# Four-layer graph network with relational and attention layers over 64 graphs

A Trainium2 kernel in raw Bass, and a series of changes to it. Each change is traced through the code, then its result is given.

The kernel holds 64 graphs of 128 nodes by 128 features in the SBUF tensor `X` and passes them through four layers in batches of `G` = 4 graphs. Each engine has its own unrolled instruction stream: the Tensor engine forms projections, scores and transposes in eight PSUM banks, the Vector engine takes maxima and statistics, the Scalar engine takes exponentials and copies out of PSUM, and Pool subtracts maxima and normalises. In layer 3 one call `layer3(t)` per engine, here a step, works on different stages of graphs `t` down to `t - 6`, and of batches before and after them. Most buffers alternate between slots by batch or graph. Named semaphores count finished graphs or batches, and `wait_ge` or `need` holds an engine until the count it needs is reached.

## The inputs

The reference program's inputs, by name, type and shape:

~~~text
x: float32 [64, 128, 128]
adj: int32 [64, 128, 128]
nodemask: float32 [64, 128]
L0_gnn_W_fwd: float32 [128, 128]
L0_gnn_W_bwd: float32 [128, 128]
L0_gnn_W_loop: float32 [128, 128]
L0_gnn_Wg_fwd: float32 [128, 128]
L0_gnn_Wg_bwd: float32 [128, 128]
L0_gnn_Wg_loop: float32 [128, 128]
L0_gnn_b_fwd: float32 [39, 128]
L0_gnn_b_bwd: float32 [39, 128]
L0_gnn_b_loop: float32 [1, 128]
L0_gnn_bg_fwd: float32 [39, 128]
L0_gnn_bg_bwd: float32 [39, 128]
L0_gnn_bg_loop: float32 [1, 128]
L1_gnn_W: float32 [128, 128]
L1_gnn_a_1: float32 [128, 1]
L1_gnn_a_2: float32 [128, 1]
L1_gnn_a_12: float32 [128, 128]
L1_gnn_W_1: float32 [128, 128]
L1_gnn_W_2: float32 [128, 128]
L2_gnn_Wq: float32 [128, 128]
L2_gnn_bq: float32 [128]
L2_gnn_Wk: float32 [128, 128]
L2_gnn_bk: float32 [128]
L2_gnn_Wv: float32 [128, 128]
L2_gnn_bv: float32 [128]
L2_gnn_Wo: float32 [128, 128]
L2_gnn_bo: float32 [128]
L3_gnn_W: float32 [128, 128]
L3_gnn_a: float32 [32]
~~~

## The kernel

This version passes the check below. Parts that the changes do not touch are left out, as marked.

~~~python
from contextlib import ExitStack
import concourse.bass as bass
from concourse import mybir
F32 = mybir.dt.float32
BF16 = mybir.dt.bfloat16
I32 = mybir.dt.int32
ALU = mybir.AluOpType
ACT = mybir.ActivationFunctionType
AX = mybir.AxisListType
GRAPHS, N, D = 64, 128, 128
LAYERS = 4
G = 4
BATCHES = GRAPHS // G
W = G * D
HEADS = 8
HD = D // HEADS
HP = 32
HQ = 4
ALPHA = 0.2
EPS = 1e-5
MASKED = -1e30
LOWEST = -3e38
REL_LAST = 40
RELS = REL_LAST - 1
def need(eng, sem, value):
    if not isinstance(value, int) or value > 0:
        eng.wait_ge(sem, value)
def need_or(eng, sem, value, before, count):
    if isinstance(value, int) and value <= 0:
        eng.wait_ge(before, count)
    else:
        eng.wait_ge(sem, value)
AHEAD, BEHIND = 4, 14
LAP, EARLY = 6, 2
def graph(t):
    return 0 <= t < GRAPHS
def real(b):
    return not isinstance(b, int) or 0 <= b < BATCHES
def every_batch(eng, body, before=False, after=0):
    for b in range(-1 if before else 0, BATCHES + after):
        body(b, b % 2, b // 2)
def later_layers(layer1, layer2, layer3):
    for t in range(BATCHES + 1):
        layer1(t)
    for t in range(-4, 0):
        layer2(t)
    for t in range(3):
        layer1(BATCHES + 1 + t)
        layer2(t)
    two_layers(layer2, layer3)
# ... lines 51 to 56 left out
def build(nc, t, out):
    ctx = ExitStack()
    with ctx:
        def sb(name, shape, dt=F32):
            return ctx.enter_context(nc.sbuf_tensor(name, shape, dt))
        sems = {}
        def sem(name):
            if name not in sems:
                sems[name] = ctx.enter_context(nc.semaphore(name))
            return sems[name]
        quad = ctx.enter_context(nc.psum_tensor("quad", [128, 2048], F32))
        pair = [quad[:, i * 1024:i * 1024 + 1024] for i in range(2)]
        pair += [ctx.enter_context(nc.psum_tensor(f"pair{i}", [128, 1024], F32))[:] for i in range(2, 4)]
        bank = [pair[i // 2][:, i % 2 * 512:i % 2 * 512 + 512] for i in range(8)]
        def cols(i, n=D):
            return slice(i * n, i * n + n)
        identf = sb("identf", [128, 128])
        identb = sb("identb", [128, 128], BF16)
        center = sb("center", [128, 128])
        headmask = sb("headmask", [128, HEADS])
        sel1 = sb("sel1", [128, HEADS * 128], BF16)
        sel2 = sb("sel2", [128, HEADS * 128], BF16)
        neghalf = sb("neghalf", [128, G])
        NAT = ["L0_gnn_W_loop", "L0_gnn_Wg_loop", "L1_gnn_W", "L1_gnn_a_12", "L2_gnn_Wq", "L2_gnn_Wk",
               "L2_gnn_Wv", "L2_gnn_Wo", "L3_gnn_W", "L0_gnn_W_fwd", "L0_gnn_Wg_fwd", "L0_gnn_W_bwd",
               "L0_gnn_Wg_bwd"]
        nat_all = sb("nat_all", [128, len(NAT) * 128])
        nat = {n: nat_all[:, cols(i)] for i, n in enumerate(NAT)}
        hg_w = {k: sb(f"hg_w_{k}", [128, 2 * D]) for k in ("loop", "fwd", "bwd")}
        hg_bias = sb("hg_bias", [128, 2 * D])
# ... lines 87 to 115 left out
        X = sb("X", [128, GRAPHS * D])
# ... lines 117 to 121 left out
        flag = sb("flag", [1, 1], I32)
        gx = sb("gx", [128, D])[:]
        xg = sb("xg", [128, D])
        xT = [sb(f"xT{s}", [128, W]) for s in range(2)]
        yb = [sb(f"yb{s}", [128, W]) for s in range(4)]
        bn = [sb(f"bn{s}", [128, G * 6]) for s in range(2)]
        mv = [sb(f"mv{s}", [128, G * 3]) for s in range(2)]
        ln = [sb(f"ln{s}", [128, 2 * G]) for s in range(2)]
        loopm = [sb(f"loopm{s}", [128, W]) for s in range(2)]
        hg = [sb(f"hg{s}", [128, 2 * W]) for s in range(2)]
        vals = [sb(f"vals{s}", [128, W]) for s in range(2)]
        work = [sb(f"work{s}", [128, 2 * W]) for s in range(2)]
        uT = [hg[s][:, 0:W] for s in range(2)]
        y2 = [hg[s][:, W:2 * W] for s in range(2)]
# ... lines 136 to 163 left out
        def v3(ap, a):
            return ap.rearrange("p (a c) -> p a c", a=a)
        def x_of(b):
            return X[:, bass.ts(b, W)]
        def adj_of(b):
            return adj[:, bass.ts(b, W)]
        def heads_of(mask, b, g):
            return mask[:, bass.ts(G * b + g, N)].unsqueeze(1).broadcast_to([128, HQ, N])
        def terms_of(b):
            return mask1[:, bass.ts(b % 2, (G - 1) * HEADS * N)]
        def y_of(L, b):
            return yb[(b + 2) % 4 if L == 3 else b % 2]
        def z_of(g, n):
            return bank[6 + g // 2][:, g % 2 * (D + 1):g % 2 * (D + 1) + n]
        def first_k(b):
            return bank[1] if b < 0 else bank[7]
        def first_q(b):
            return bank[5] if b < 0 else bank[7]
        def rows_of(t):
            return RING3[t % 5]
        def pv_bank(g):
            return bank[6] if g < GRAPHS - 1 else bank[4]
        def proj(t):
            return bank[0] if t < 0 else bank[6]
        def out_bank(b):
            return bank[5] if b == BATCHES - 2 else bank[6]
        prep = []
        def add(dst, lhsT, rhs=None, after=-1):
            prep.append((dst, lhsT, rhs, after))
            return len(prep) - 1
# ... lines 194 to 216 left out
        def prep_bank(i):
            return bank[(1, 2, 6, 7)[i % 4]]
        def prep_copies(eng, copy, steps):
            for i in steps:
                dst = prep[i][0]
                eng.wait_ge(sem("prep_mm"), i + 1)
                copy(dst, prep_bank(i)[:, 0:dst.shape[-1]]).then_inc(sem("prep"), 1)
# ... lines 224 to 242 left out
        STEPS = GRAPHS * (RELS + 1)
        def read_flag(eng):
            eng.wait_ge(sem("flag_set"), 1)
            return eng.value_load(flag[0:1, 0:1], min_val=0, max_val=1)
        def if_general(eng, value, body):
            with eng.If(value > 0):
                eng.wait_ge(sem("L0_norm_done"), BATCHES)
                body(eng)
                eng.wait_ge(sem("G_again"), 16 * BATCHES)
# ... lines 252 to 267 left out
                def load(i, g, loop, r):
                    need(sp, sem("G_sum"), i)
                    sp.dma_start(gx, t["x"][bass.ds(g, 1)].rearrange("g n d -> (g n) d")).then_inc(sem("G_x"), 16)
                    sp.dma_start(ga, t["adj"][bass.ds(g, 1)].rearrange("g n d -> (g n) d")).then_inc(sem("G_adj"), 16)
# ... lines 272 to 285 left out
        def find_flag(dve):
            dve.wait_ge(sem("top_mm"), 1)
            nc.vector.tensor_reduce(toprow[:], bank[0][0:1, 0:128], AX.X, ALU.max).then_inc(sem("top_set"), 1)
            dve.wait_ge(sem("top_set"), 2)
            nc.vector.tensor_scalar(flag[:], toprow[:], 1.0, None, ALU.is_ge).then_inc(sem("flag_set"), 1)
# ... lines 291 to 295 left out
                def bias(r):
                    dve.wait_ge(sem("G_onehot"), GRAPHS * (r + 1))
                    dve.wait_ge(sem("G_bias"), 64 * (r + 1))
                    nc.vector.tensor_scalar(rel[:], rel[:], 1.0, None, ALU.add).then_inc(sem("G_rel"), 1)
# ... lines 300 to 365 left out
                def step(i, g, loop, r):
                    act.wait_ge(sem("G_hg"), i + 1)
                    gate = v3(ghg, 4)[:, 1:(2 if loop else 4):2, :]
                    nc.scalar.activation(gate, gate, ACT.Sigmoid).then_inc(sem("G_gate"), 1)
# ... lines 370 to 408 left out
        def _(sp):
            for b in range(BATCHES):
                sp.dma_start(v3(x_of(b), G), t["x"][bass.ts(b, G)].rearrange("g n d -> n g d"))\
                  .then_inc(sem(f"x_loaded{b}"), 16)
                sp.dma_start(v3(adj_of(b), G), t["adj"][bass.ts(b, G)].rearrange("g n m -> n g m"))\
                  .then_inc(sem(f"adj_loaded{b}"), 16)
            general_sync(sp, read_flag(sp))
            sp.wait_ge(sem("pool_ready"), 1)
            sp.wait_ge(sem("L1_logits_mm"), BATCHES)
            for i in range(2 * (G - 1)):
                sp.dma_start(mask1[:, bass.ts(i, HEADS * N)], sel1[:]).then_inc(sem("L3_terms"), 16)
            sp.wait_ge(sem("L3_terms"), 32 * (G - 1))
            def terms(b):
                sp.wait_ge(sem("L3_eT"), b + 1)
                need(sp, sem("L3_s_mm"), G * (b - 1))
                for h in range(HEADS):
                    to = terms_of(b)[2 * HEADS + h:2 * HEADS + h + 65:32, :].rearrange("p (g c) -> p g c", g=G - 1)
                    sp.dma_start(to[:, :, cols(h)], eT[b % 2][h:h + 65:32, D:].rearrange("p (g c) -> p g c", g=G - 1))                      .then_inc(sem("L3_terms"), 16)
            for b in range(4):
                terms(b)
            for b in range(BATCHES):
                if real(b + 4):
                    terms(b + 4)
                sp.wait_ge(sem("L3_norm_done"), b + 1)
                sp.dma_start(out[bass.ts(b, G)].rearrange("g n d -> n g d"), v3(x_of(b), G)).then_inc(sem("stored"), 16)
            sp.wait_ge(sem("stored"), 16 * BATCHES)
        def norm_pow(pool, L, b, s, turn):
            pool.wait_ge(sem(f"L{L}_stats_done"), b + 1)
            nc.gpsimd.tensor_tensor(ln[s][:, G:2 * G], ln[s][:, G:2 * G], neghalf[:], ALU.pow)\
              .then_inc(sem("rstd"), 1)
            pool.wait_ge(sem("rstd"), BATCHES * L + b + 1)
        def norm_scale(L, b, s, graphs):
            for g in graphs:
                last = nc.gpsimd.tensor_scalar(x_of(b)[:, cols(g)], y_of(L, b)[:, cols(g)], ln[s][:, g:g + 1],
                                               ln[s][:, G + g:G + g + 1], ALU.add, ALU.mult)
            if g == G - 1:
                last.then_inc(sem(f"L{L}_norm_done"), 1)
        def norm_pool(pool, L, b, s, turn):
            norm_pow(pool, L, b, s, turn)
            norm_scale(L, b, s, range(G))
        def y_slot_free(dve, L, b):
# ... lines 450 to 458 left out
        def stats_nodes(dve, L, b, s, graphs):
            dve.wait_ge(sem(f"L{L}_y_done"), b + 1)
            for g in graphs:
                nc.vector.bn_stats(bn[s][:, cols(g, 6)], y_of(L, b)[:, cols(g)])
        def stats_done(dve, L, s):
            dve.drain()
            for g in range(G):
                nc.vector.bn_aggr(mv[s][:, 3 * g:3 * g + 2], bn[s][:, cols(g, 6)])
            dve.drain()
            m = v3(mv[s][:], G)
            nc.vector.tensor_reduce(ln[s][:, 0:G], m[:, :, 0:1], AX.X, ALU.add, negate=True)
            nc.vector.tensor_reduce(ln[s][:, G:2 * G], m[:, :, 1:3], AX.X, ALU.add).then_inc(sem(f"L{L}_stats_done"), 1)
        def stats_dve(dve, L, b, s):
            stats_nodes(dve, L, b, s, range(G))
            stats_done(dve, L, s)
        @block.gpsimd
        def _(pool):
            nc.gpsimd.memset(bias_rest[:], 0.0)
            nc.gpsimd.memset(minus_one[:], -1.0)
            nc.gpsimd.memset(identf[:], 0.0).then_inc(sem("pool_set"), 1)
            steps = 1
            pool.wait_ge(sem("pool_set"), steps)
# ... lines 481 to 487 left out
            nc.gpsimd.memset(ones[:], 1.0)
            nc.gpsimd.tensor_copy(identb[:], identf[:]).then_inc(sem("ident"), 1)
            nc.gpsimd.memset(neghalf[:], -0.5)
            for s in range(2):
# ... lines 492 to 494 left out
            nc.gpsimd.memset(sel1[:], 0.0)
            nc.gpsimd.memset(sel2[:], 0.0).then_inc(sem("pool_set"), 1)
            steps += 1
            pool.wait_ge(sem("pool_set"), steps)
# ... lines 499 to 505 left out
            select(center[:], [[1, 128]], 2 - 2 * D, fill=0.0)
            nc.gpsimd.memset(ep[:], 0.0).then_inc(sem("pool_set"), 1)
            pool.wait_ge(sem("pool_set"), steps + 1)
            nc.gpsimd.memset(ep[:].rearrange("p (g q c) -> p g q c", g=G, q=4)[:, :, 0:3, 2 * HEADS:3 * HEADS], 1.0)\
              .then_inc(sem("pool_ready"), 1)
            def layer0(b, s, turn):
                if b == BATCHES - 1:
                    value.append(read_flag(pool))
                norm_pool(pool, 0, b, s, turn)
# ... lines 515 to 535 left out
            def layer2(t):
                if graph(t):
                    pool.wait_ge(sem("L2_max"), t + 1)
                    nc.gpsimd.tensor_tensor(v3(P2[t % 3], HEADS), v3(P2[t % 3], HEADS),
                                            nmx2[t % 2][:].unsqueeze(2).broadcast_to([128, HEADS, N]), ALU.add)\
                      .then_inc(sem("L2_less_max"), 1)
                b, j = t // G, t % G
                if j == 2 and real(b):
                    if b == 0:
                        pool.wait_ge(sem("bo_set"), 1)
                    pool.wait_ge(sem("L2_xT_mm"), b + 1)
                    x = v3(x_of(b), G)
                    nc.gpsimd.tensor_tensor(x, x, bo2[:].unsqueeze(1).broadcast_to([128, G, D]), ALU.add)\
                      .then_inc(sem("L2_x_bo"), 1)
                b, j = t // G - 3, t % G
                if j == 3 and real(b):
                    norm_pow(pool, 2, b, b % 2, b // 2)
                    norm_scale(2, b, b % 2, (0, 1))
                if j == 0 and real(b - 1):
                    norm_scale(2, b - 1, (b - 1) % 2, (2, 3))
            def layer3(t):
                if graph(t - 1):
                    pool.wait_ge(sem("L3_max"), t)
                    p = rows_of(t - 1)
                    nc.gpsimd.tensor_tensor(v3(p, HEADS), v3(p, HEADS),
                                            nmx2[(t - 1) % 2][:].unsqueeze(2).broadcast_to([128, HEADS, N]), ALU.subtract)\
                      .then_inc(sem("L3_less_max"), 1)
                b, j = t // G, t % G
                if j == 0 and real(b - 2):
                    pool.wait_ge(sem("L3_on"), G * (b - 1))
                    y = y_of(3, b - 2)
                    nc.gpsimd.tensor_tensor(y[:], y[:], x_of(b - 2), ALU.add).then_inc(sem("L3_y_done"), 1)
                if j == 3 and real(b - 2):
                    norm_pow(pool, 3, b - 2, b % 2, b // 2)
                    norm_scale(3, b - 2, b % 2, (0, 1))
                if j == 0 and real(b - 3):
                    norm_scale(3, b - 3, (b - 3) % 2, (2, 3))
            later_layers(layer1, layer2, layer3)
        @block.scalar
        def _(act):
            def row(ap, n):
                return ap.rearrange("a n -> (a n)").partition_broadcast(128) if len(ap.shape) == 2 else ap.partition_broadcast(128)
            def col(ap):
                return ap.rearrange("n a -> n a") if len(ap.shape) == 2 else ap.unsqueeze(1)
# ... lines 580 to 622 left out
            def layer1(t):
# ... lines 624 to 629 left out
                if real(b):
                    s = b % 2
                    act.wait_ge(sem("L1_less_max"), b + 1)
                    need(act, sem("L1_pT_mm"), b - 1)
                    nc.scalar.activation(e1[s][:], lk[s], ACT.Exp).then_inc(sem("L1_exp"), 1)
                b = t - 3
                if real(b):
                    act.wait_ge(sem("L1_z"), b + 1)
                    need(act, sem("L1_y_done"), b - 1)
                    nc.scalar.activation(elu[b % 2][:], z1[b % 2][:], ACT.Relu, bias=minus_one[:], scale=-1.0).then_inc(sem("L1_neg"), 1)
                b = t - 1
                if real(b):
                    act.wait_ge(sem("L1_logits_mm"), b + 1)
                    need(act, sem("L1_leaky"), b - 1)
                    nc.scalar.mul(small_t[b % 2][:], bank[2], ALPHA).then_inc(sem("L1_scaled"), 1)
                if real(t):
                    act.wait_ge(sem("L1_xT_mm"), t + 1)
                    need(act, sem("L1_xw_mm"), t - 1)
                    if t == 0:
                        act.wait_ge(sem("ones_row"), 2)
                    nc.scalar.copy(xT[t % 2][0:D - 1, :], bank[0][0:D - 1, :]).then_inc(sem("L1_xT"), 1)
                b = t - 2
                if real(b):
                    act.wait_ge(sem("L1_pT_mm"), b + 1)
                    need(act, sem("L1_z_mm"), b - 1)
                    nc.scalar.copy(pT1[b % 2], bank[4]).then_inc(sem("L1_pT"), 1)
                b = t - 3
                if real(b):
                    act.wait_ge(sem("L1_neg"), b + 1)
                    nc.scalar.activation(elu[b % 2][:], elu[b % 2][:], ACT.Exp, scale=-1.0).then_inc(sem("L1_elu_exp"), 1)
                b = t - 1
                if real(b):
# ... lines 662 to 668 left out
                        last = nc.scalar.activation(v3(xw1[s][:, cols(i, 2 * D)], 2), v3(bank[3 + 2 * i], 2)[:, :, cols(0)],
                                                    ACT.Identity, bias=minus_one[:])
                    last.then_inc(sem("L1_xw"), 1)
            def slope(t):
                if graph(t):
                    act.wait_ge(sem("L3_s_mm"), t + 1)
                    need(act, sem("L3_max"), t - 1)
                    nc.scalar.activation(t3[t % 2], pair[t % 2], ACT.Relu, scale=ALPHA - 1.0).then_inc(sem("L3_scaled"), 1)
            def layer2(t):
                b, j = t // G, t % G
                if GRAPHS <= t < GRAPHS + EARLY:
                    slope(t - GRAPHS)
                if j == 1 and real(b + 1):
                    act.wait_ge(sem("L2_xT_mm"), b + 2)
                    need(act, sem("L2_v_mm"), b)
                    nc.scalar.copy(xT[(b + 1) % 2][:], proj(t - 1)).then_inc(sem("L2_xT"), 1)
                if t in (GRAPHS - 3, GRAPHS + 1):
                    first = t - GRAPHS + 3 >> 2
                    act.wait_ge(sem("L3_xT_mm"), first + 1)
                    nc.scalar.copy(xT[first][:], bank[6]).then_inc(sem("L3_xT"), 1)
                if t == GRAPHS - 1:
                    act.wait_ge(sem("L3_eT_mm"), 1)
                    nc.scalar.copy(eT[0][:], bank[7].bitcast(BF16)[:, 0:W]).then_inc(sem("L3_eT"), 1)
                if t == GRAPHS:
                    act.wait_ge(sem("L3_v_mm"), 1)
                    act.wait_ge(sem("L2_pv_mm"), GRAPHS - G)
                    nc.scalar.copy(vx[0][:].rearrange("p (a c) -> p a c", c=HP)[:, :, 0:HD],
                                   v3(bank[7], G * HEADS)).then_inc(sem("L3_v"), 1)
                if j == 1 and real(b):
                    act.wait_ge(sem("L2_v_mm"), b + 1)
                    need(act, sem("L2_pv_mm"), G * (b - 1))
                    nc.scalar.copy(vx[b % 2][:].rearrange("p (a c) -> p a c", c=HP)[:, :, 0:HD],
                                   v3(bank[7], G * HEADS)).then_inc(sem("L2_v"), 1)
                if j == 2 and real(b + 1):
                    act.wait_ge(sem("L2_k_mm"), b + 2)
                    need(act, sem("L2_s_mm"), G * b)
                    if b == -1:
                        act.wait_ge(sem("kmask_set"), 2)
                        act.wait_ge(sem("mask2_made"), BATCHES)
                    k = kk[(b + 1) % 2].rearrange("p (g e n) -> p e g n", g=G, e=2)
                    for e in range(2):
                        last = nc.scalar.activation(k[:, e], v3(first_k(b), G), ACT.Identity, bias=bk2[:, e:e + 1],
                                                    scale=evenodd[:, e:e + 1])
                    last.then_inc(sem("L2_k"), 1)
                if j == 3 and real(b + 1):
                    act.wait_ge(sem("L2_q_mm"), b + 2)
                    need(act, sem("L2_s_mm"), G * b)
                    nc.scalar.activation(qT[(b + 1) % 2], first_q(b), ACT.Identity, bias=qk_bias[:, 2:3],
                                         scale=HD ** -0.5).then_inc(sem("L2_q"), 1)
                if graph(t - 3):
                    act.wait_ge(sem("L2_pv_mm"), t - 2)
                    need(act, sem("L2_out_mm"), t - 4)
                    nc.scalar.copy(oT[(t - 3) % 2][:], pv_bank(t - 3)[:, 0:2 * N]).then_inc(sem("L2_oT"), 1)
                if graph(t - 1):
                    act.wait_ge(sem("L2_less_max"), t)
                    p = P2[(t - 1) % 3]
                    nc.scalar.activation(p, p, ACT.Exp).then_inc(sem("L2_exp"), 1)
                if graph(t - 2):
                    act.wait_ge(sem("L2_pT_mm"), t - 1)
                    need(act, sem("L2_pv_mm"), t - 3)
                    nc.scalar.copy(pT2[t % 2], pair[2]).then_inc(sem("L2_pT"), 1)
            def values_out(b):
                act.wait_ge(sem("L3_v_mm"), b + 1)
                need(act, sem("L3_pv_mm"), G * (b - 1))
                nc.scalar.copy(vx[b % 2][:].rearrange("p (a c) -> p a c", c=HP)[:, :, 0:HD],
                               v3(bank[6], G * HEADS)).then_inc(sem("L3_v"), 1)
            def layer3(t):
                g = t - 5
                if graph(g):
                    act.wait_ge(sem("L3_pT_mm"), g + 1)
                    need(act, sem("L3_pv_mm"), g - 1)
                    nc.scalar.copy(pT2[g % 2], pair[2]).then_inc(sem("L3_pT"), 1)
                b, k = (t + AHEAD - 1) // G, (t + AHEAD - 1) % G
                if real(b) and b > 0:
                    if k == 0 and b > 1:
                        act.wait_ge(sem("L3_xT_mm"), b + 1)
                        need(act, sem("L3_v_mm"), b - 1)
                        nc.scalar.copy(xT[b % 2][:], bank[6]).then_inc(sem("L3_xT"), 1)
                if t == 4:
                    values_out(1)
                if graph(t - 3):
                    act.wait_ge(sem("L3_less_max"), t - 2)
                    p = rows_of(t - 3)
                    nc.scalar.activation(p, p, ACT.Exp).then_inc(sem("L3_exp"), 1)
                if t >= EARLY:
                    slope(t)
                if graph(g):
                    act.wait_ge(sem("L3_pv_mm"), g + 1)
                    need(act, sem("L3_out_mm"), g - 1)
                    nc.scalar.copy(oT[g % 2][:], bank[7][:, 0:2 * N]).then_inc(sem("L3_oT"), 1)
            later_layers(layer1, layer2, layer3)
        def split_e(dve, b, o):
            e = v3(o[:, 0:G * 2 * HEADS], G)
            dve.wait_ge(sem("L3_e_mm"), b + 1)
            need(dve, sem("L3_eT_mm"), b)
            for part in range(3):
                at = v3(ep[:], G)[:, :, 32 * part:32 * part + 2 * HEADS]
                need(dve, sem("L3_split"), 5 * b + 2 * part)
                nc.vector.tensor_copy(at, e).then_inc(sem("L3_split"), 1)
                if part < 2:
                    dve.wait_ge(sem("L3_split"), 5 * b + 2 * part + 1)
                    nc.vector.tensor_tensor(e, e, at, ALU.subtract).then_inc(sem("L3_split"), 1)
        @block.vector
        def _(dve):
            for s in range(2):
                nc.vector.memset(v3(mv[s][:], G)[:, :, 2:3], EPS)
            nc.vector.memset(bias3[:], 0.0).then_inc(sem("dve_set"), 1)
            dve.wait_ge(sem("dve_set"), 1)
            dve.wait_ge(sem("bias_loaded"), 96)
            for part in range(3):
                row = slice(32 * part, 32 * part + 1)
                nc.vector.tensor_copy(bias_part[:], bias_rest[:]).then_inc(sem("bias_split"), 1)
# ... lines 781 to 787 left out
            for s in range(2):
                nc.vector.memset(vx[s][:], 0.0).then_inc(sem("dve_set"), 1)
            dve.wait_ge(sem("dve_set"), 3)
            for s in range(2):
                nc.vector.memset(vx[s][:].rearrange("p (a c) -> p a c", c=HP)[:, :, HD:HD + 1], 1.0)
            def layer0(b, s, turn):
                if real(b):
# ... lines 795 to 798 left out
                    if b == BATCHES - 1:
                        dve.wait_ge(sem("L0_top"), BATCHES)
                        nc.vector.tensor_reduce(topmost[:], top[:], AX.X, ALU.max).then_inc(sem("top_set"), 1)
                    dve.wait_ge(sem("L0_gate"), b + 1)
                    for i in range(2):
# ... lines 804 to 814 left out
                if b == BATCHES - 1:
                    dve.wait_ge(sem("L0_hg_mm"), BATCHES)
                    for i in range(2):
                        nc.vector.memset(xT[i][96:128, :], 1.0).then_inc(sem("ones_row"), 1)
            every_batch(dve, layer0, after=1)
            general_dve(dve, read_flag(dve))
            masks_of_heads(dve)
            def layer1(t):
# ... lines 823 to 831 left out
                if real(b):
# ... lines 833 to 836 left out
                    dve.wait_ge(sem("L1_leaky"), b + 1)
                    nc.vector.tensor_reduce(nm1[s][:], v3(lk[s], G), AX.X, ALU.max, negate=True).then_inc(sem("L1_max"), 1)
                b = t - 3
                if real(b):
# ... lines 841 to 849 left out
                      .then_inc(sem("L1_rden"), 1)
                    dve.wait_ge(sem("L1_rden"), b + 1)
                    for g in range(G):
                        last = nc.vector.scalar_tensor_tensor(z1[s][:, cols(g)], z_of(g, D), rd1[s][:, g:g + 1],
                                                              xw1[s][:, cols(g)], ALU.mult, ALU.add)
                    last.then_inc(sem("L1_z"), 1)
            def terms_out(b):
                dve.wait_ge(sem("L3_eT_mm"), b + 1)
                need(dve, sem("L3_s_mm"), G * (b - 1))
                nc.vector.tensor_copy(eT[b % 2][:], bank[6].bitcast(BF16)[:, 0:W]).then_inc(sem("L3_eT"), 1)
            def leaky_max(t):
                if graph(t):
                    p = rows_of(t)
                    if 2 <= t <= 4:
                        dve.wait_ge(sem("L2_pT_mm"), GRAPHS - 4 + t)
                    if t <= 1:
                        dve.wait_ge(sem("L2_less_max"), GRAPHS - 1 + t)
                    dve.wait_ge(sem("L3_scaled"), t + 1)
                    need(dve, sem("L3_pT_mm"), t - 4)
                    need(dve, sem("L3_less_max"), t - 1)
                    for h in range(HEADS):
                        last = nc.vector.tensor_tensor_reduce(p[:, cols(h)], pair[t % 2][:, cols(h)], t3[t % 2][:, cols(h)],
                                                              1.0, LOWEST, ALU.add, ALU.max, nmx2[t % 2][:, h:h + 1])
                    last.then_inc(sem("L3_max"), 1)
            def layer2(t):
                b, j = t // G, t % G
                if GRAPHS <= t < GRAPHS + EARLY:
                    leaky_max(t - GRAPHS)
                if t == GRAPHS + 2:
                    split_e(dve, 1, bank[6])
                if t == GRAPHS + 3:
                    terms_out(1)
                if graph(t):
                    p = P2[t % 3].rearrange("p (s e n) -> p s e n", s=4, e=2)
                    s = quad[:].rearrange("p (s e n) -> p s e n", s=4, e=4)[:, :, 0:2]
                    dve.wait_ge(sem("L2_s_mm"), t + 1)
                    need(dve, sem("L2_pT_mm"), t - 2)
                    nc.vector.tensor_tensor(p, s, mask2[:, cols(t)].unsqueeze(1).unsqueeze(1).broadcast_to([128, 4, 2, N]), ALU.add)\
                      .then_inc(sem("L2_masked"), 1)
                if t == GRAPHS - 2:
                    split_e(dve, 0, bank[7])
                if j == 2 and real(b - 3):
                    stats_done(dve, 2, (b - 3) % 2)
                if graph(t):
                    dve.wait_ge(sem("L2_masked"), t + 1)
                    need(dve, sem("L2_less_max"), t - 1)
                    nc.vector.tensor_reduce(nmx2[t % 2][:], v3(P2[t % 3], HEADS), AX.X, ALU.max, negate=True)\
                      .then_inc(sem("L2_max"), 1)
                g = t - 4
                if graph(g):
                    o = bank[7][:, 0:2 * N].rearrange("p (h c) -> p h c", h=HEADS)
                    dve.wait_ge(sem("L2_out_mm"), g + 1)
                    nc.vector.reciprocal(rd3[g % 2][:], o[:, :, HD]).then_inc(sem("L2_rden"), 1)
                    if g % G == 0:
                        need(dve, sem("L2_onT_mm"), g // G - 1)
                    dve.wait_ge(sem("L2_rden"), g + 1)
                    nc.vector.tensor_tensor(v3(on[g // G % 2][:, cols(g % G)], HEADS), o[:, :, 0:HD],
                                            rd3[g % 2][:].unsqueeze(2).broadcast_to([128, HEADS, HD]), ALU.mult)\
                      .then_inc(sem("L2_on"), 1)
                if j < 2 and real(b - 3):
                    stats_nodes(dve, 2, b - 3, (b - 3) % 2, (2 * j, 2 * j + 1))
                last = b - 2 == BATCHES - 1
                if j == (0 if last else 2) and real(b - 2):
                    dve.wait_ge(sem("L2_onT_mm"), b - 1)
                    need(dve, sem("L2_o_mm"), b - 2)
                    nc.vector.tensor_copy(onT, out_bank(b - 2)).then_inc(sem("L2_onT"), 1)
                if j == (1 if last else 3) and real(b - 2):
                    dve.wait_ge(sem("L2_o_mm"), b - 1)
                    dve.wait_ge(sem("L2_x_bo"), b - 1)
                    y_slot_free(dve, 2, b - 2)
                    nc.vector.tensor_tensor(yb[b % 2][:], out_bank(b - 2), x_of(b - 2), ALU.add).then_inc(sem("L2_y_done"), 1)
            def layer3(t):
                g = t - 6
                o = bank[7][:, 2 * N:4 * N].rearrange("p (h c) -> p h c", h=HEADS)
                if graph(g):
                    if g % G == 0:
                        y_slot_free(dve, 3, g // G)
                    dve.wait_ge(sem("L3_out_mm"), g + 1)
                    nc.vector.reciprocal(rd3[g % 2][:], o[:, :, HD]).then_inc(sem("L3_rden"), 1)
                    dve.wait_ge(sem("L3_rden"), g + 1)
                    nc.vector.tensor_tensor(v3(y_of(3, g // G)[:, cols(g % G)], HEADS), o[:, :, 0:HD],
                                            rd3[g % 2][:].unsqueeze(2).broadcast_to([128, HEADS, HD]), ALU.mult)\
                      .then_inc(sem("L3_on"), 1)
                b, k = (t + AHEAD - 1) // G, (t + AHEAD - 1) % G
                if k == 2 and real(b) and b > 1:
                    terms_out(b)
                b, j = t // G, t % G
                if t > EARLY:
                    leaky_max(t - 1)
                b, k = (t + AHEAD - 1) // G, (t + AHEAD - 1) % G
                if k == 3 and real(b) and b > 1:
                    dve.wait_ge(sem("L3_v_mm"), b + 1)
                    need(dve, sem("L3_pv_mm"), G * (b - 1))
                    nc.vector.tensor_copy(vx[b % 2][:].rearrange("p (a c) -> p a c", c=HP)[:, :, 0:HD],
                                          v3(bank[6], G * HEADS)).then_inc(sem("L3_v"), 1)
                if k == 1 and real(b) and b > 1:
                    split_e(dve, b, bank[6])
                b = t // G
                if j == 3 and real(b - 2):
                    stats_done(dve, 3, b % 2)
                if j in (1, 2) and real(b - 2):
                    stats_nodes(dve, 3, b - 2, b % 2, (2 * j - 2, 2 * j - 1))
            later_layers(layer1, layer2, layer3)
        @block.tensor
        def _(pe):
# ... lines 955 to 958 left out
            def transposes(dst, src, n):
                for i in range(n):
                    last = nc.tensor.transpose(dst[:, cols(i)], src[:, cols(i)], identf[:])
                return last
            def layer0(b, s, turn):
# ... lines 964 to 974 left out
                if real(b + 1):
                    pe.wait_ge(sem(f"x_loaded{b + 1}"), 16)
                    need(pe, sem("L0_xT"), b + 1)
                    transposes(bank[0], x_of(b + 1), G).then_inc(sem("L0_xT_mm"), 1)
                if b == BATCHES:
                    pe.wait_ge(sem("top_set"), 1)
# ... lines 981 to 994 left out
            def layer1(t):
                b = t - 1
                if real(b):
                    s = b % 2
                    pe.wait_ge(sem("L1_xT"), b + 1)
                    need(pe, sem("L1_uT"), b)
                    mm(bank[1], bil[:], xT[s][:], start=True, stop=True).then_inc(sem("L1_u_mm"), 1)
                    need(pe, sem("L1_leaky"), b)
                    mm(bank[2], identb[:], mask1[:, bass.ts(b, W)], start=True, stop=False)
                if real(t):
                    pe.wait_ge(sem("L0_norm_done"), t + 1)
                    need(pe, sem("L1_xT"), t)
                    transposes(bank[0], x_of(t), G).then_inc(sem("L1_xT_mm"), 1)
                if real(b):
                    pe.wait_ge(sem("L1_uT"), b + 1)
# ... lines 1010 to 1031 left out
            def scores(t):
                b, j = t // G, t % G
                if not graph(t):
                    return
                if j == 0:
                    pe.wait_ge(sem("L3_eT"), b + 1)
                if t < 2:
                    pe.wait_ge(sem("L2_masked"), GRAPHS)
                need(pe, sem("L3_max"), t - 1)
                for i in range(2):
                    o = bank[2 * (t % 2) + i]
                    mm(o, identb[:], heads_of(mask2, b, j), start=True, stop=False)
                    if j == 1 and i == 0:
                        pe.wait_ge(sem("L3_terms"), 32 * (G - 1) + 16 * HEADS * (b + 1))
                    if j:
                        last = mm(o, eT[b % 2][:, cols(j)], terms_of(b)[:, cols(2 * j - 2 + i, HQ * N)], start=False, stop=True)
                        continue
                    mm(o, eT[b % 2][:, cols(j)], sel1[:, cols(i, HQ * 128)], start=False, stop=False)
                    for h in range(HQ):
                        last = mm(o[:, cols(h)], sel2[:, cols(HQ * i + h)], eT[b % 2][:, cols(j)],
                                  start=False, stop=h == HQ - 1)
                last.then_inc(sem("L3_s_mm"), 1)
            def logit_terms(b, o):
                for i in range(G):
                    last = mm(o[:, cols(i, 2 * HEADS)], xT[b % 2][:, cols(i)], wh_w[:, D:], start=True, stop=True)
                last.then_inc(sem("L3_e_mm"), 1)
            def terms_back(b, o):
                pe.wait_ge(sem("L3_split"), 5 * (b + 1))
                for i in range(G):
                    last = nc.tensor.transpose(o.bitcast(BF16)[:, cols(i)], ep[:, cols(i)], identb[:])
                last.then_inc(sem("L3_eT_mm"), 1)
            def values(b, o):
                for i in range(G):
                    last = mm(o[:, cols(i)], xT[b % 2][:, cols(i)], wh_w[:, 0:D], start=True, stop=True)
                last.then_inc(sem("L3_v_mm"), 1)
            def back(b):
                if b < BATCHES - 2:
# ... lines 1069 to 1071 left out
                else:
                    pe.wait_ge(sem("L3_v"), 2)
                pe.wait_ge(sem("L2_on"), G * (b + 1))
                transposes(out_bank(b), on[b % 2], G).then_inc(sem("L2_onT_mm"), 1)
            def project_out(b):
                pe.wait_ge(sem("L2_onT"), b + 1)
                for g in range(G):
                    last = mm(out_bank(b)[:, cols(g)], onT[:, cols(g)], oT_w[:], start=True, stop=True)
                last.then_inc(sem("L2_o_mm"), 1)
            def layer2(t):
# ... lines 1082 to 1152 left out
                if graph(g):
# ... lines 1154 to 1163 left out
                    if t == GRAPHS - 1:
                        pe.wait_ge(sem("L3_eT"), 1)
                    if t == GRAPHS:
                        pe.wait_ge(sem("L3_v"), 1)
                    transposes(bank[7], oT[g % 2], 2).then_inc(sem("L2_out_mm"), 1)
                if j == 0 and real(b + 1):
                    pe.wait_ge(sem("L1_norm_done"), b + 2)
# ... lines 1171 to 1173 left out
                    need(pe, sem("L2_y_done"), b - 2)
                    transposes(proj(t), x_of(b + 1), G).then_inc(sem("L2_xT_mm"), 1)
                if t == GRAPHS - 4:
                    pe.wait_ge(sem("L2_norm_done"), 1)
                    pe.wait_ge(sem("L2_oT"), t - 2)
                    pe.wait_ge(sem("L2_y_done"), b - 2)
                    transposes(proj(t), x_of(0), G).then_inc(sem("L3_xT_mm"), 1)
                if t == GRAPHS + 2:
                    back(BATCHES - 2)
# ... lines 1183 to 1187 left out
                if t == GRAPHS + 5:
                    pe.wait_ge(sem("L3_xT"), 3)
                    project_out(BATCHES - 1)
            def layer3(t):
                if t >= LAP:
                    scores(t)
                g = t - 5
                if graph(g):
                    pe.wait_ge(sem("L3_pT"), g + 1)
                    need(pe, sem("L3_on"), g)
                    if g % G == 0:
                        pe.wait_ge(sem("L3_v"), g // G + 1)
                    for h in range(HEADS):
                        last = mm(bank[7][HP * (h % 4):HP * (h % 4) + HP, cols(h // 4)],
                                  vx[g // G % 2][:, cols(HEADS * (g % G) + h, HP)], pT2[g % 2][:, cols(h)],
                                  start=True, stop=True)
                    last.then_inc(sem("L3_pv_mm"), 1)
                if graph(t - 4):
                    pe.wait_ge(sem("L3_exp"), t - 3)
                    need_or(pe, sem("L3_pT"), t - 4, sem("L2_y_done"), BATCHES - 1)
                    for i in range(2):
                        last = transposes(bank[4 + i], rows_of(t - 4)[:, cols(i, W)], HQ)
                    last.then_inc(sem("L3_pT_mm"), 1)
                if graph(g):
                    pe.wait_ge(sem("L3_oT"), g + 1)
                    transposes(bank[7][:, 2 * N:4 * N], oT[g % 2], 2).then_inc(sem("L3_out_mm"), 1)
                b, k = (t + AHEAD) // G, (t + AHEAD) % G
                if real(b) and b > 0:
                    o = bank[6]
                    if k == 0:
                        pe.wait_ge(sem("L2_norm_done"), b + 1)
                        pe.wait_ge(sem("L3_v"), b)
                        if b == 1:
                            pe.wait_ge(sem("L2_oT"), GRAPHS - 2)
                        if b == 2:
                            pe.wait_ge(sem("L2_onT"), BATCHES)
                        transposes(o, x_of(b), G).then_inc(sem("L3_xT_mm"), 1)
                    if k == 1:
                        pe.wait_ge(sem("L3_xT"), b + 1)
                        if b == 1:
                            pe.wait_ge(sem("L2_oT"), GRAPHS - 1)
                        if b == 2:
                            pe.wait_ge(sem("L2_y_done"), BATCHES)
                        logit_terms(b, o)
                    if k == 2:
                        terms_back(b, o)
                    if k == 3:
                        pe.wait_ge(sem("L3_eT"), b + 1)
                        values(b, o)
            later_layers(layer1, layer2, layer3)
def kernel(**inputs):
    import numpy as np
    import concourse.bacc as bacc
    from concourse.bass_utils import run_bass_kernel_spmd
    nc = bacc.Bacc("TRN2", target_bir_lowering=False, num_devices=1)
    arrays, handles = {}, {}
    for name, value in inputs.items():
        a = np.ascontiguousarray(value)
        arrays[f"in_{name}"] = a
        handles[name] = nc.dram_tensor(f"in_{name}", a.shape, mybir.dt.from_np(a.dtype), kind="ExternalInput").ap()
    out = nc.dram_tensor("out", (GRAPHS, N, D), F32, kind="ExternalOutput").ap()
    build(nc, handles, out)
    result = run_bass_kernel_spmd(nc, [arrays], core_ids=[0])
    return result.results[0]["out"]
~~~

## The check

Each version is built for the chip and then run in the instruction-level simulator with its race detector on. The run must end, and the outputs must be finite and agree with the reference within bounds. A version can fail by a data race (a PSUM bank conflict among them), a semaphore race, a deadlock, NaN or inf, wrong values, a read of memory that it has not written, or a refusal by the build. The simulator fills memory that was never written with NaN and refuses most reads of bytes that still belong to an earlier tile.

## Change 1, to the kernel above

~~~diff
--- before.py
+++ after.py
@@ -77,6 +77,7 @@
         sel1 = sb("sel1", [128, HEADS * 128], BF16)
         sel2 = sb("sel2", [128, HEADS * 128], BF16)
         neghalf = sb("neghalf", [128, G])
+        eps4 = sb("eps4", [128, G])
         NAT = ["L0_gnn_W_loop", "L0_gnn_Wg_loop", "L1_gnn_W", "L1_gnn_a_12", "L2_gnn_Wq", "L2_gnn_Wk",
                "L2_gnn_Wv", "L2_gnn_Wo", "L3_gnn_W", "L0_gnn_W_fwd", "L0_gnn_Wg_fwd", "L0_gnn_W_bwd",
                "L0_gnn_Wg_bwd"]
@@ -125,8 +126,8 @@
         xT = [sb(f"xT{s}", [128, W]) for s in range(2)]
         yb = [sb(f"yb{s}", [128, W]) for s in range(4)]
         bn = [sb(f"bn{s}", [128, G * 6]) for s in range(2)]
-        mv = [sb(f"mv{s}", [128, G * 3]) for s in range(2)]
-        ln = [sb(f"ln{s}", [128, 2 * G]) for s in range(2)]
+        mv = [sb(f"mv{s}", [128, G * 2]) for s in range(2)]
+        rstd = [sb(f"rstd{s}", [128, G]) for s in range(2)]
         loopm = [sb(f"loopm{s}", [128, W]) for s in range(2)]
         hg = [sb(f"hg{s}", [128, 2 * W]) for s in range(2)]
         vals = [sb(f"vals{s}", [128, W]) for s in range(2)]
@@ -434,13 +435,12 @@
             sp.wait_ge(sem("stored"), 16 * BATCHES)
         def norm_pow(pool, L, b, s, turn):
             pool.wait_ge(sem(f"L{L}_stats_done"), b + 1)
-            nc.gpsimd.tensor_tensor(ln[s][:, G:2 * G], ln[s][:, G:2 * G], neghalf[:], ALU.pow)\
-              .then_inc(sem("rstd"), 1)
-            pool.wait_ge(sem("rstd"), BATCHES * L + b + 1)
+            nc.gpsimd.tensor_tensor(rstd[s][:], rstd[s][:], neghalf[:], ALU.pow)
+            pool.drain()
         def norm_scale(L, b, s, graphs):
             for g in graphs:
-                last = nc.gpsimd.tensor_scalar(x_of(b)[:, cols(g)], y_of(L, b)[:, cols(g)], ln[s][:, g:g + 1],
-                                               ln[s][:, G + g:G + g + 1], ALU.add, ALU.mult)
+                last = nc.gpsimd.tensor_scalar(x_of(b)[:, cols(g)], y_of(L, b)[:, cols(g)], mv[s][:, 2 * g:2 * g + 1],
+                                               rstd[s][:, g:g + 1], ALU.subtract, ALU.mult)
             if g == G - 1:
                 last.then_inc(sem(f"L{L}_norm_done"), 1)
         def norm_pool(pool, L, b, s, turn):
@@ -463,11 +463,10 @@
         def stats_done(dve, L, s):
             dve.drain()
             for g in range(G):
-                nc.vector.bn_aggr(mv[s][:, 3 * g:3 * g + 2], bn[s][:, cols(g, 6)])
+                nc.vector.bn_aggr(mv[s][:, cols(g, 2)], bn[s][:, cols(g, 6)])
             dve.drain()
             m = v3(mv[s][:], G)
-            nc.vector.tensor_reduce(ln[s][:, 0:G], m[:, :, 0:1], AX.X, ALU.add, negate=True)
-            nc.vector.tensor_reduce(ln[s][:, G:2 * G], m[:, :, 1:3], AX.X, ALU.add).then_inc(sem(f"L{L}_stats_done"), 1)
+            nc.vector.tensor_tensor(rstd[s][:], m[:, :, 1], eps4[:], ALU.add).then_inc(sem(f"L{L}_stats_done"), 1)
         def stats_dve(dve, L, b, s):
             stats_nodes(dve, L, b, s, range(G))
             stats_done(dve, L, s)
@@ -746,16 +745,16 @@
                         nc.scalar.copy(xT[b % 2][:], bank[6]).then_inc(sem("L3_xT"), 1)
                 if t == 4:
                     values_out(1)
-                if graph(t - 3):
-                    act.wait_ge(sem("L3_less_max"), t - 2)
-                    p = rows_of(t - 3)
-                    nc.scalar.activation(p, p, ACT.Exp).then_inc(sem("L3_exp"), 1)
                 if t >= EARLY:
                     slope(t)
                 if graph(g):
                     act.wait_ge(sem("L3_pv_mm"), g + 1)
                     need(act, sem("L3_out_mm"), g - 1)
                     nc.scalar.copy(oT[g % 2][:], bank[7][:, 0:2 * N]).then_inc(sem("L3_oT"), 1)
+                if graph(t - 3):
+                    act.wait_ge(sem("L3_less_max"), t - 2)
+                    p = rows_of(t - 3)
+                    nc.scalar.activation(p, p, ACT.Exp).then_inc(sem("L3_exp"), 1)
             later_layers(layer1, layer2, layer3)
         def split_e(dve, b, o):
             e = v3(o[:, 0:G * 2 * HEADS], G)
@@ -770,8 +769,7 @@
                     nc.vector.tensor_tensor(e, e, at, ALU.subtract).then_inc(sem("L3_split"), 1)
         @block.vector
         def _(dve):
-            for s in range(2):
-                nc.vector.memset(v3(mv[s][:], G)[:, :, 2:3], EPS)
+            nc.vector.memset(eps4[:], EPS)
             nc.vector.memset(bias3[:], 0.0).then_inc(sem("dve_set"), 1)
             dve.wait_ge(sem("dve_set"), 1)
             dve.wait_ge(sem("bias_loaded"), 96)
@@ -933,6 +931,8 @@
                 b, k = (t + AHEAD - 1) // G, (t + AHEAD - 1) % G
                 if k == 2 and real(b) and b > 1:
                     terms_out(b)
+                if k == 1 and real(b) and b > 1:
+                    split_e(dve, b, bank[6])
                 b, j = t // G, t % G
                 if t > EARLY:
                     leaky_max(t - 1)
@@ -942,8 +942,6 @@
                     need(dve, sem("L3_pv_mm"), G * (b - 1))
                     nc.vector.tensor_copy(vx[b % 2][:].rearrange("p (a c) -> p a c", c=HP)[:, :, 0:HD],
                                           v3(bank[6], G * HEADS)).then_inc(sem("L3_v"), 1)
-                if k == 1 and real(b) and b > 1:
-                    split_e(dve, b, bank[6])
                 b = t // G
                 if j == 3 and real(b - 2):
                     stats_done(dve, 3, b % 2)
~~~

The change drops `ln`, has the Vector engine add `eps4` to the variance in `rstd`, lets Pool read means from `mv` with `pool.drain()` replacing the `rstd` semaphore, and moves layer 3's exponential later and `split_e` earlier. Two things are to be checked: whether each `mv[s]` stays unwritten until `norm_scale` has read it, and whether the reordered `L3_exp` and `L3_split` waits form no cycle.

`stats_done` fills `mv[s]` with four `bn_aggr` and holds no wait; `norm_scale` reads the means. In layer 3 Pool scales batch c in steps 4c+11 and 4c+12, and only in step 4c+16 issues the add that raises `L3_y_done` to c+3. `stats_nodes` waits for c+3 before the slot's next write in step 4c+19. By the Trainium skill's GPSIMD page a core starts a Pool instruction after its share of the previous one, so the reads are over. Elsewhere `ln[s]` was written by this wait-free function and read by the same calls, so what ordered it stands ahead of `bn_aggr` too.

Scalar step t awaits `scores(t)`, which opens Tensor step t from t = 6, that step's `L3_pv_mm`, then `L3_less_max` from Pool step t-2. Tensor step t+1 awaits the exponential.

`split_e` in Vector step t needs `logit_terms` from Tensor step t-1, and `terms_back` in Tensor step t awaits its 5 increments. `leaky_max(t - 1)`, now behind it, serves `scores(t + 1)`. Every wait points backwards.

Verdict: it passes the check.

Result: the version passed the check.

## Change 2, on top of change 1

~~~diff
--- before.py
+++ after.py
@@ -739,7 +739,7 @@
                     nc.scalar.copy(pT2[g % 2], pair[2]).then_inc(sem("L3_pT"), 1)
                 b, k = (t + AHEAD - 1) // G, (t + AHEAD - 1) % G
                 if real(b) and b > 0:
-                    if k == 0 and b > 1:
+                    if k == 0 and b == 2:
                         act.wait_ge(sem("L3_xT_mm"), b + 1)
                         need(act, sem("L3_v_mm"), b - 1)
                         nc.scalar.copy(xT[b % 2][:], bank[6]).then_inc(sem("L3_xT"), 1)
@@ -931,8 +931,10 @@
                 b, k = (t + AHEAD - 1) // G, (t + AHEAD - 1) % G
                 if k == 2 and real(b) and b > 1:
                     terms_out(b)
-                if k == 1 and real(b) and b > 1:
-                    split_e(dve, b, bank[6])
+                if k == 0 and real(b) and b > 2:
+                    dve.wait_ge(sem("L3_xT_mm"), b + 1)
+                    need(dve, sem("L3_v_mm"), b - 1)
+                    nc.vector.tensor_copy(xT[b % 2][:], bank[6]).then_inc(sem("L3_xT"), 1)
                 b, j = t // G, t % G
                 if t > EARLY:
                     leaky_max(t - 1)
@@ -942,6 +944,8 @@
                     need(dve, sem("L3_pv_mm"), G * (b - 1))
                     nc.vector.tensor_copy(vx[b % 2][:].rearrange("p (a c) -> p a c", c=HP)[:, :, 0:HD],
                                           v3(bank[6], G * HEADS)).then_inc(sem("L3_v"), 1)
+                if k == 1 and real(b) and b > 1:
+                    split_e(dve, b, bank[6])
                 b = t // G
                 if j == 3 and real(b - 2):
                     stats_done(dve, 3, b % 2)
@@ -1039,11 +1043,6 @@
                 for i in range(2):
                     o = bank[2 * (t % 2) + i]
                     mm(o, identb[:], heads_of(mask2, b, j), start=True, stop=False)
-                    if j == 1 and i == 0:
-                        pe.wait_ge(sem("L3_terms"), 32 * (G - 1) + 16 * HEADS * (b + 1))
-                    if j:
-                        last = mm(o, eT[b % 2][:, cols(j)], terms_of(b)[:, cols(2 * j - 2 + i, HQ * N)], start=False, stop=True)
-                        continue
                     mm(o, eT[b % 2][:, cols(j)], sel1[:, cols(i, HQ * 128)], start=False, stop=False)
                     for h in range(HQ):
                         last = mm(o[:, cols(h)], sel2[:, cols(HQ * i + h)], eT[b % 2][:, cols(j)],
@@ -1189,7 +1188,7 @@
             def layer3(t):
                 if t >= LAP:
                     scores(t)
-                g = t - 5
+                g = t - 4
                 if graph(g):
                     pe.wait_ge(sem("L3_pT"), g + 1)
                     need(pe, sem("L3_on"), g)
@@ -1200,15 +1199,12 @@
                                   vx[g // G % 2][:, cols(HEADS * (g % G) + h, HP)], pT2[g % 2][:, cols(h)],
                                   start=True, stop=True)
                     last.then_inc(sem("L3_pv_mm"), 1)
-                if graph(t - 4):
-                    pe.wait_ge(sem("L3_exp"), t - 3)
-                    need_or(pe, sem("L3_pT"), t - 4, sem("L2_y_done"), BATCHES - 1)
+                if graph(t - 3):
+                    pe.wait_ge(sem("L3_exp"), t - 2)
+                    need_or(pe, sem("L3_pT"), t - 3, sem("L2_y_done"), BATCHES - 1)
                     for i in range(2):
-                        last = transposes(bank[4 + i], rows_of(t - 4)[:, cols(i, W)], HQ)
+                        last = transposes(bank[4 + i], rows_of(t - 3)[:, cols(i, W)], HQ)
                     last.then_inc(sem("L3_pT_mm"), 1)
-                if graph(g):
-                    pe.wait_ge(sem("L3_oT"), g + 1)
-                    transposes(bank[7][:, 2 * N:4 * N], oT[g % 2], 2).then_inc(sem("L3_out_mm"), 1)
                 b, k = (t + AHEAD) // G, (t + AHEAD) % G
                 if real(b) and b > 0:
                     o = bank[6]
@@ -1232,6 +1228,9 @@
                     if k == 3:
                         pe.wait_ge(sem("L3_eT"), b + 1)
                         values(b, o)
+                if graph(g):
+                    pe.wait_ge(sem("L3_oT"), g + 1)
+                    transposes(bank[7][:, 2 * N:4 * N], oT[g % 2], 2).then_inc(sem("L3_out_mm"), 1)
             later_layers(layer1, layer2, layer3)
 def kernel(**inputs):
     import numpy as np
~~~

The change moves later `xT` copies to the Vector engine, drops the `terms_of` path from `scores`, and shifts the Tensor engine's `layer3` stages one step earlier with the `L3_out_mm` transposes last. Two things are to be checked: whether `L3_oT` can reach `g + 1` before the next `scores` is issued, and whether the sync engine's reads of `eT` finish before `terms_out` overwrites it.

Tensor step t now ends with `pe.wait_ge(sem("L3_oT"), g + 1)` for `g = t - 4`. The Scalar copy that gives this increment still uses `g = t - 5`, so it sits in Scalar step t+1, behind `slope(t + 1)`. At t = 5 the Tensor engine waits for `L3_oT` ≥ 2. That copy is behind `slope(6)`, which waits for `L3_s_mm` ≥ 7. The seventh increment is `scores(6)`, which opens Tensor step 6, behind the wait for `L3_oT`. The circle is closed. At t = 4 the wait is for 1, behind `slope(5)` and so behind `scores(5)`; no placement of `scores(5)` lets the Tensor engine past step 5.

`terms(b)` reads `eT[b % 2]` by DMA. The removed `L3_terms` wait put those reads ahead of the batch's later scores. `terms_out(b + 2)` waits only for `L3_eT_mm` and `L3_s_mm`, and neither follows the DMAs now, which is a second fault. Its first overwrite, batch 2, needs `terms_back` in Tensor step 6, so the deadlock comes first.

Verdict: it deadlocks.

Result: the version deadlocked.

~~~text
DeadlockException: Deadlock detected!
simulate(): machine quiescent with 36 timeline(s) still parked — deadlock:
  core 0 I-10497: parked on DeviceAcquire { device: Engine { engine: PE, component: WAIT_STAGE }, role: OTHER, parts: DeviceParts { mask: 65535, mode: 0 } }
  core 0 I-10497: parked on SemWait { wait: SyncWait { sync_type: semaphore, id: 228, ant_name: Some("L3_oT"), wait_mode: sem_ge_imm, wait_value: Some(1), wait_reg: None }, receive_overhead_ns: 29 }
  core 0 I-10498: parked on DeviceAcquire { device: Engine { engine: PE, component: WAIT_STAGE }, role: OTHER, parts: DeviceParts { mask: 65535, mode: 0 } }
  core 0 I-10500: parked on DeviceAcquire { device: Engine { engine: PE, component: WAIT_STAGE }, role: OTHER, parts: DeviceParts { mask: 65535, mode: 0 } }
[cut]
~~~

## Change 3, on top of change 1

~~~diff
--- before.py
+++ after.py
@@ -739,7 +739,7 @@
                     nc.scalar.copy(pT2[g % 2], pair[2]).then_inc(sem("L3_pT"), 1)
                 b, k = (t + AHEAD - 1) // G, (t + AHEAD - 1) % G
                 if real(b) and b > 0:
-                    if k == 0 and b > 1:
+                    if k == 0 and b == 2:
                         act.wait_ge(sem("L3_xT_mm"), b + 1)
                         need(act, sem("L3_v_mm"), b - 1)
                         nc.scalar.copy(xT[b % 2][:], bank[6]).then_inc(sem("L3_xT"), 1)
@@ -751,6 +751,8 @@
                     act.wait_ge(sem("L3_pv_mm"), g + 1)
                     need(act, sem("L3_out_mm"), g - 1)
                     nc.scalar.copy(oT[g % 2][:], bank[7][:, 0:2 * N]).then_inc(sem("L3_oT"), 1)
+                if k == 3 and real(b) and b > 1:
+                    values_out(b)
                 if graph(t - 3):
                     act.wait_ge(sem("L3_less_max"), t - 2)
                     p = rows_of(t - 3)
@@ -931,17 +933,16 @@
                 b, k = (t + AHEAD - 1) // G, (t + AHEAD - 1) % G
                 if k == 2 and real(b) and b > 1:
                     terms_out(b)
-                if k == 1 and real(b) and b > 1:
-                    split_e(dve, b, bank[6])
+                if k == 0 and real(b) and b > 2:
+                    dve.wait_ge(sem("L3_xT_mm"), b + 1)
+                    need(dve, sem("L3_v_mm"), b - 1)
+                    nc.vector.tensor_copy(xT[b % 2][:], bank[6]).then_inc(sem("L3_xT"), 1)
                 b, j = t // G, t % G
                 if t > EARLY:
                     leaky_max(t - 1)
                 b, k = (t + AHEAD - 1) // G, (t + AHEAD - 1) % G
-                if k == 3 and real(b) and b > 1:
-                    dve.wait_ge(sem("L3_v_mm"), b + 1)
-                    need(dve, sem("L3_pv_mm"), G * (b - 1))
-                    nc.vector.tensor_copy(vx[b % 2][:].rearrange("p (a c) -> p a c", c=HP)[:, :, 0:HD],
-                                          v3(bank[6], G * HEADS)).then_inc(sem("L3_v"), 1)
+                if k == 1 and real(b) and b > 1:
+                    split_e(dve, b, bank[6])
                 b = t // G
                 if j == 3 and real(b - 2):
                     stats_done(dve, 3, b % 2)
~~~

The change gives layer 3's `xT` copies after batch 2 to the Vector engine, gives the later `vx` copies to the Scalar engine through `values_out`, and places `split_e` after `leaky_max`. Two things are to be checked: whether increments of `L3_xT` from two engines, and those of `L3_v`, arrive in batch order, and whether the moved waits on `bank[6]` results form no cycle with `leaky_max` and `slope`.

Batch 2's `xT` copy stays in Scalar step 5; from batch 3 the copy is in Vector step 4b-3, after `L3_xT_mm` ≥ b+1. The transposes of batch 3, in Tensor step 8, follow `logit_terms(2, o)` of step 5, which waits for `L3_xT` ≥ 3, so the third increment precedes the fourth. Every `L3_v` increment now comes from the Scalar engine, in batch order. The slot waits are `L3_v_mm` ≥ b-1 and `L3_pv_mm` ≥ 4(b-1). By the Trainium skill's TensorE page matmuls complete in program order, so these cover all readers of batch b-2.

The `xT` copy needs transposes from the end of Tensor step 4b-4 and serves the end of step 4b-3. `split_e` in Vector step 4b-2 follows `leaky_max(4b-3)`, whose `slope` belongs to Scalar step 4b-3, and serves the end of Tensor step 4b-2.

`values_out(b)` in Scalar step 4b follows `slope(4b)` and the `oT` copy. These need the scores and `L3_pv_mm` of Tensor step 4b, both ahead of the transposes there that await `L3_v`. No wait looks forward.

Verdict: it passes the check.

Result: the version passed the check.
